# A change to a kernel

A Trainium2 kernel in raw Bass. Each change is traced through the code before it is run; then its result is given, and at the end why.

## The inputs

From the reference program:

~~~python
kernel_name = 'mk_flamingo_gated_d1_seqx_r4_231fa4'
~~~

The reference program's inputs, by name, type and shape:

~~~text
x: float32 [8, 512, 256]
ctx_1024: float32 [8, 512, 256]
g_xattn: float32 [1]
g_ffn: float32 [1]
L0_xattn_Wq: float32 [256, 256]
L0_xattn_Wkv: float32 [256, 512]
L0_xattn_Wout: float32 [256, 256]
L0_xattn_bout: float32 [256]
L0_ffn_w_red: float32 [256, 16]
L0_ffn_wg: float32 [8, 16]
L0_ffn_w1: float32 [8, 256, 1024]
L0_ffn_b1: float32 [8, 1024]
L0_ffn_w2: float32 [8, 1024, 256]
L0_ffn_b2: float32 [8, 256]
~~~

## The kernel

This version passes the check below. Parts that the changes do not touch are left out, as marked.

~~~python
from contextlib import ExitStack
import concourse.bass as bass
from concourse import mybir
F32 = mybir.dt.float32
BF16 = mybir.dt.bfloat16
I32 = mybir.dt.int32
U32 = mybir.dt.uint32
ALU = mybir.AluOpType
ACT = mybir.ActivationFunctionType
AX = mybir.AxisListType
P = 128
B, T, D = 8, 512, 256
TM = 512
KEYS = TM + T
HEADS, DH = 16, 16
QUADS = 4
HQ = HEADS // QUADS
CH = 8
PK = 16 * 2 * HQ
NB = T // P
KB = KEYS // P
KC = D // P
HALVES = 2
COLS = T + KEYS
EPS = 1e-5
SCALE = DH ** -0.5
Q_PART = (0, 0, 1, 1, 0, 2)
K_PART = (0, 1, 0, 1, 2, 0)
TERMS = len(Q_PART)
SROWS = TERMS * DH
MROWS = 2 * HQ
E, FF, GD = 8, 1024, 16
FC = FF // P
TOK = B * T
WIDE = KC * 2 * FF
# ... lines 36 to 43 left out
    def __init__(self, sem, base=0):
        self.sem, self.base, self.n = sem, base, 0
    def add(self, ins, k=1):
# ... lines 47 to 49 left out
    def wait(self, eng):
        eng.wait_ge(self.sem, self.base + self.n)
class Ring:
    def __init__(self, depth, before, names):
        self.depth, self.before = depth, before
# ... lines 55 to 65 left out
        if i >= self.depth:
            return self.start(b, kind[0]) + i - self.depth + 1
        n = self.before if kind[0] else self.n0
        back = [n - j for j in range(n) if j % self.depth == i][-1:]
        return self.start(b, kind[0]) - back[0] + 1 if back else 0
def peel(count, body):
    for p in range(count):
        body(p)
# ... lines 74 to 79 stand in the diff
        at = lambda q, lo, n: c["W1"][:, q * (NQ + NK + NV) + lo:q * (NQ + NK + NV) + lo + n]
        self.qs = [at(q, 0, NQ).rearrange("p (h n) -> p h n", h=HQ) for q in range(QUADS)]
        self.ks = [at(q, NQ, NK).rearrange("p (h n) -> p h n", h=HQ) for q in range(QUADS)]
# ... lines 83 to 88 stand in the diff
        for dst, part, lo, hi in ((ar.qs[q], Q_PART[t], 0, T), (ar.ks[q], K_PART[t], T, COLS)):
            sp.dma_start(dst[DH * t:DH * (t + 1), :, :],
                         parts_d[bass.ds(b, 1), hf, part, o:o + HQ * DH, lo:hi]
                         .rearrange("a (h d) n -> d (a h) n", h=HQ)).then_inc(ar.stk_in[q], 16)
def load_v(sp, ar, v_d, b, q):
    sp.dma_start(ar.vq[q].rearrange("p k h d -> p (k h d)"),
                 v_d[bass.ds(b, 1), :, q * 1024:(q + 1) * 1024].rearrange("a p n -> p (a n)")).then_inc(ar.v_in[q], 16)
def project(nc, c, ar, x, ctx, wq, wkv, parts_d, v_d, before):
    with ExitStack() as s:
        def sb(name, shape, dt):
            return s.enter_context(nc.sbuf_tensor(name, shape, dt))
        def sem(name):
            return s.enter_context(nc.semaphore(name))
        wq_s = sb("wq_s", [P, KC, D], F32)
        wkv_s = sb("wkv_s", [P, KC, 2 * D], F32)
        xc = [sb(f"xc{p}", [P, KB, D], F32) for p in range(2)]
        st = sb("st1", [P, NB, 6], F32)
        mv = sb("mv1", [P, NB, 2], F32)
        ve = sb("ve1", [P, NB], F32)
        rs = sb("rs1", [P, NB], F32)
        xcT = [sb(f"xcT{p}", [P, KC, KEYS], F32) for p in range(2)]
# ... lines 110 to 117 stand in the diff
        stat_done, mean_done, var_done, rstd_done, norm_done = (
            sem(n) for n in ("stat_done", "mean_done", "var_done", "rstd_done", "norm_done"))
        tr_done, tr_out = sem("tr_done"), sem("tr_out")
        qk_done, first_out, rest_out, second_out, third_out = (
            sem(n) for n in ("qk_done", "first_out", "rest_out", "second_out", "third_out"))
# ... lines 123 to 131 stand in the diff
                body(0, p, False)
            with eng.Fori(1, B // 2 - 1) as i:
                for p in range(2):
                    body(i, p, False)
            for p in range(2):
                body(B // 2 - 1, p, p == 1)
        def load(sp, b, p):
            sp.dma_start(xc[p][:, 0:NB, :], ctx[bass.ds(b, 1)].rearrange("a (n p) d -> p (a n) d", p=P)).then_inc(x_in[p], 16)
            sp.dma_start(xc[p][:, NB:KB, :], x[bass.ds(b, 1)].rearrange("a (n p) d -> p (a n) d", p=P)).then_inc(x_in[p], 16)
# ... lines 141 to 145 left out
        def fill(pool, p):
            pool.memset(vs[p][:], 1.0).then_inc(ones_set, 1)
        before(first_loads, lambda pool: fill(pool, 0))
        with nc.Block() as block:
            @block.sync
            def _(sp):
                def store(b):
                    p = b % 2
                    for hf in range(HALVES):
                        sp.wait_ge(third_out, UN * b + 3 * (hf + 1))
                        sp.wait_ge(first_out, UN * b + 3 * (hf + 1))
                        sp.dma_start(parts_d[b:b + 1, hf].rearrange("a c p n -> p (a c) n"), part[p][hf][:]).then_inc(part_st[p][hf], 16)
                    sp.wait_ge(v_out, 4 * b + 4)
                    sp.dma_start(v_d[b:b + 1].rearrange("a p n -> p (a n)"),
                                 vs[p][:].rearrange("p a b c d -> p (a b c d)")).then_inc(v_st[p], 16)
                for b in range(B):
                    if b + 2 < B:
                        sp.wait_ge(tr_done, 4 * b + 4)
                        load(sp, b + 2, b % 2)
                    store(b)
                    if b == 1:
                        for hf in range(HALVES):
                            sp.wait_ge(part_st[0][hf], 16)
                        sp.wait_ge(v_st[0], 16)
# ... lines 170 to 179 stand in the diff
                    pool.wait_ge(mean_done, b + 1)
                    pool.sem_inc(passed_pool, 1)
                    pool.tensor_scalar(ve[:], mv[:, :, 1], EPS, None, ALU.add).then_inc(var_done, 1)
                    pool.wait_ge(var_done, b + 1)
                    pool.tensor_tensor(rs[:], ve[:], c["mhalf"][:, 0:NB], ALU.pow).then_inc(rstd_done, 1)
                rstd(0)
                fill(pool, 1)
                def body(i, p, last):
                    b = 2 * i + p
                    for u in range(UN):
                        hf, k = u // 3, ORDER[u % 3]
                        pool.wait_ge(second_out, UN * b + u + 1)
                        pool.tensor_tensor(part[p][hf][:, 2, k * 512:(k + 1) * 512], rest[u % 2][:],
                                           part[p][hf][:, 1, k * 512:(k + 1) * 512], ALU.subtract).then_inc(third_out, 1)
                        if u == 1 and not last:
# ... lines 195 to 197 left out
            def _(dve):
# ... lines 199 to 208 left out
                def normalise(i, p):
                    b = 2 * i + p
                    X = xc[p][:, NB:KB, :]
                    dve.wait_ge(mean_done, b + 1)
                    dve.wait_ge(rstd_done, b + 1)
                    for n in range(NB):
                        ins = dve.tensor_scalar(X[:, n, :], X[:, n, :], mv[:, n, 0:1], rs[:, n:n + 1], ALU.subtract, ALU.mult)
                    ins.then_inc(norm_done, 1)
                def body(i, p, last):
                    b = 2 * i + p
                    after = (i + p, 1 - p)
                    for u in range(UN):
# ... lines 221 to 235 stand in the diff
                normalise(0, 0)
                batches(dve, body)
            @block.scalar
            def _(act):
# ... lines 240 to 252 stand in the diff
                    act.wait_ge(rest_out, UN * b + u + 1)
                    act.activation(part[p][hf][:, 1, k * 512:(k + 1) * 512], rest[u % 2][:], ACT.Copy).then_inc(second_out, 1)
                def body(i, p, last):
                    b = 2 * i + p
                    for u in range(UN):
                        first(i, p, u)
                        if u > 0:
                            second(i, p, u - 1)
                        if u == 2 and not last:
                            columns(b + 1, 1 - p, 0)
                            columns(b + 1, 1 - p, 1)
                    if not last:
                        columns(b + 1, 1 - p, 2)
                        columns(b + 1, 1 - p, 3)
                    second(i, p, UN - 1)
                    if isinstance(i, int) and i == 0:
                        act.wait_ge(ones_set, p + 1)
                    wait(act, v_st[p], 16 * i)
                    for t in range(4):
                        act.wait_ge(v_done, 4 * b + t + 1)
                        for n in range(2):
                            ins = act.activation(vs[p][:, :, 2 * t + n, :, 0:DH],
                                                 psV[t % 2][:, n, :].rearrange("p (q h d) -> p q h d", q=QUADS, h=HQ), ACT.Copy)
# ... lines 276 to 280 left out
            def _(pe):
                def columns(i, p, t):
                    b, half, k = 2 * i + p, t // 2, t % 2
# ... lines 284 to 287 left out
                    wait(pe, tr_out, 4 * b + t - 1)
                    for n in range(NB):
                        ins = pe.transpose(psT[t % 2][:, n * P:(n + 1) * P],
                                           xc[p][:, NB * half + n, k * P:(k + 1) * P], c["ident"][:])
                    ins.then_inc(tr_done, 1)
                def body(i, p, last):
                    b = 2 * i + p
                    after = (i + p, 1 - p)
                    pe.wait_ge(tr_out, 4 * b + 2)
                    for u in range(UN):
                        hf, k = u // 3, ORDER[u % 3]
                        if u == 1:
                            pe.wait_ge(tr_out, 4 * b + 4)
                        wait(pe, rest_out, UN * b + u - 2)
# ... lines 302 to 312 stand in the diff
                            for kc in range(KC):
# ... lines 314 to 319 stand in the diff
                batches(pe, body)
def w1_views(c, w):
    n = 2 * KC * 2 * FF
    v = c["W1"][:, w * n:(w + 1) * n].rearrange("p (k a n) -> p k a n", a=2, n=FF)
    return v[:, :, 0, :], v[:, :, 1, :], c[f"wide{w % 2}"][:].rearrange("p (k n) -> p k n", n=FF)
def load_w1(sp, c, w1, w, w1_in):
    sp.dma_start(w1_views(c, w)[2], w1[2 * w:2 * w + 2].rearrange("e (k p) n -> p (e k) n", p=P)).then_inc(w1_in[w % 2], 16)
def high_w1(act, c, w, w1_in, w1_hi):
    hi, lo, t = w1_views(c, w)
    act.wait_ge(w1_in[w % 2], 16 * (w // 2) + 16)
    act.activation(hi, t, ACT.Copy).then_inc(w1_hi, 1)
def low_w1(eng, c, w, w1_hi):
    hi, lo, t = w1_views(c, w)
    eng.wait_ge(w1_hi, w + 1)
    return eng.tensor_tensor(lo, t, hi, ALU.subtract)
# ... lines 335 to 341 stand in the diff
        def sem(name):
            return s.enter_context(nc.semaphore(name))
# ... lines 344 to 350 stand in the diff
        pk = [sb(f"pk{k}", [P, T], F32) for k in range(KC)]
        ot = [sb(f"ot{k}", [P, T], F32) for k in range(KC)]
        lc = sb("lc", [P, T // CH], F32)
        li = sb("li", [P, T // CH], F32)
        xres = sb("xres", [P, NB, D], F32)
        row = sb("row", [P, NB, ROW], F32)
        st = sb("st2", [P, NB, 6], F32)
# ... lines 358 to 360 left out
        hT = sb("hT", [P, KC, T], F32)
# ... lines 362 to 389 left out
        psA = [s.enter_context(nc.psum_tensor(f"psA{p}", [P, KEYS], F32)) for p in range(2)]
        psS = [s.enter_context(nc.psum_tensor(f"psS{p}", [P, 512], F32)) for p in range(3)]
        psO = s.enter_context(nc.psum_tensor("psO", [P, 512], F32))
# ... lines 393 to 397 left out
        row_done, row_read = sem("row_done"), sem("row_read")
# ... lines 399 to 420 left out
        def ahead(q, u, last):
            d = 1 if u < 8 else 2
            if last and q + d >= QUADS:
                return None
            return d, (2 + u // 4) % HQ, u % 4
# ... lines 426 to 428 left out
        STEPS = [(q, u) for q in range(QUADS) for u in range(16)]
        def row_names(first, last):
            for q, u in STEPS:
                if ahead(q, u, last):
# ... lines 433 to 435 left out
            if last:
                for j in TAIL_ROW.values():
                    yield "end", j
        def col_names(first, last):
            for q, u in STEPS:
                for k in range(len(banks(u // 4))):
                    yield "exp", q, u, k
                if u == SHIFT_AT and not (last and q == QUADS - 1):
                    yield "shift", q
                if not first and (q, u) in TAIL_COL:
                    yield "tail", TAIL_COL[q, u]
            if last:
                for j in TAIL_COL.values():
                    yield "end", j
        rows_r = Ring(2, PRO, row_names)
        cols_r = Ring(3, 2, col_names)
        END = (False, True)
        def iterate(eng, body):
            body(0, True, False)
            with eng.Fori(1, B - 1) as b:
                body(b, False, False)
            body(B - 1, False, True)
        with nc.Block() as block:
            @block.sync
            def _(sp):
                def load_x(b):
                    sp.dma_start(xres[:], x[bass.ds(b, 1)].rearrange("a (n p) d -> p (a n) d", p=P)).then_inc(x_in, 16)
                def send_shift(q, read):
                    sp.wait_ge(col_read, read)
                    src = mT[q % 2]
                    sp.dma_start(qs[q][SROWS:SROWS + MROWS, :, :],
                                 src[:].unsqueeze(1).to_broadcast([MROWS, HQ, T])).then_inc(shift_in, 16)
                def repack(n, q):
                    sp.wait_ge(o_out, n + 1)
                    for h in range(HQ):
                        o, r = 64 * (q % 2) + DH * h, raw[q % 2]
                        sp.dma_start(pk[q // 2][o:o + DH, :], r[32 * h:32 * h + DH, :]).then_inc(pk_in[q % 2], 16)
                        sp.dma_start(sums_d[HQ * q + h:HQ * q + h + 1, :], r[32 * h + DH:32 * h + DH + 1, :]).then_inc(pk_in[q % 2], 16)
# ... lines 474 to 476 left out
                    sp.dma_start(lc[:], sums_d.rearrange("h (c n) -> (h c) n", c=CH)).then_inc(l_in, 16)
                def spread(tb):
                    sp.wait_ge(l_inv, tb + 1)
                    sp.dma_start(inv_d.rearrange("h (c n) -> (h c) n", c=CH), li[:]).then_inc(l_st, 16)
                    sp.wait_ge(l_st, 16 * (tb + 1))
                    for k in range(KC):
                        for h in range(P // DH):
# ... lines 484 to 489 stand in the diff
                def body(b, first, last):
                    kind = (first, last)
                    for q in range(QUADS):
                        n = b * QUADS + q
                        bn, qn = (b, q + 3) if q == 0 else (b + 1, q - 1)
                        if q == 0 or not last:
                            wait(sp, col_done, cols_r.start(b, first) if q == 0 else cols_r.count(b, kind, "exp", q - 1, 15, 0))
                            load_stack(sp, ar, parts_d, bn, qn)
                            wait(sp, pv_done, 4 * n)
                            load_v(sp, ar, v_d, bn, qn)
                        if q == 1 and not first:
                            sp.wait_ge(ot_done, KC * b)
                        if not (first and q == 0):
                            repack(n - 1, (q - 1) % QUADS)
# ... lines 504 to 514 left out
                        if not (last and q == QUADS - 1):
                            send_shift((q + 1) % QUADS, cols_r.count(b, kind, "shift", q))
# ... lines 517 to 519 left out
                sp.wait_ge(pv_done, 4 * B * QUADS)
                sp.wait_ge(row_out, 16 * NB * (B - 1))
                repack(B * QUADS - 1, QUADS - 1)
                collect(B - 1)
                spread(B - 1)
# ... lines 525 to 535 left out
            def _(pool):
# ... lines 537 to 542 left out
                def divide(tb):
                    pool.wait_ge(x_in, 16 * (tb + 1))
                    pool.tensor_tensor(xres[:], xres[:], c["boutb"][:].unsqueeze(1).to_broadcast([P, NB, D]), ALU.add).then_inc(xb_done, 1)
                    pool.wait_ge(r_in, 16 * (P // DH) * KC * (tb + 1))
                    for k in range(KC):
# ... lines 548 to 554 left out
                def clear(b, kind, q, g):
                    for k, at in enumerate((0, 512) if g == 2 else (0, 2 * P)):
# ... lines 557 to 559 left out
                        pool.affine_select(out=diagonal, in_=diagonal, compare_op=ALU.is_ge, fill=0.0, base=0,
                                           pattern=[[0, HQ], [1, P]], channel_multiplier=-1).then_inc(cleared, 1)
# ... lines 562 to 570 left out
                def body(b, first, last):
                    kind = (first, last)
                    for q in range(QUADS):
# ... lines 574 to 583 left out
                            pool.wait_ge(row_out, 16 * NB * b)
                iterate(pool, body)
                divide(B - 1)
                low_w1(pool, c, 1, w1_hi).then_inc(w1_lo[1], 1)
                rstd(B - 1)
                scatter(B - 1)
                pool.wait_ge(row_out, 16 * NB * B)
            @block.vector
# ... lines 592 to 598 stand in the diff
                    dve.tensor_copy(mp[:, :, 0, :], nm[q % 2][:]).then_inc(shift_made, 1)
                    dve.wait_ge(shift_made, N_M * n + 1)
                    dve.tensor_tensor(mp[:, :, 1, :], nm[q % 2][:], mp[:, :, 0, :], ALU.subtract).then_inc(shift_made, 1)
                def inverse_sums(tb):
                    dve.wait_ge(l_in, 16 * (tb + 1))
                    dve.reciprocal(li[:], lc[:]).then_inc(l_inv, 1)
                dve.memset(ones[:], 1.0)
                dve.memset(pad[:], 0.0).then_inc(pad_set, 1)
# ... lines 607 to 615 stand in the diff
                    ps = lambda j: psA[rows_r.bank(kind, name, j)]
                    bank = lambda j: ps(j)[:, 0:NB * E].rearrange("p (n e) -> p n e", e=E)
                    def x1(n):
                        if n == 0:
                            dve.wait_ge(xb_done, tb + 1)
                        dve.wait_ge(row_done, rows_r.count(b, kind, name, n))
                        dve.tensor_tensor(row[:, n, 0:D], ps(n)[:, 0:D], xres[:, n, :], ALU.add).then_inc(row_read, 1)
                    def token():
                        dve.wait_ge(row_read, rows_r.count(b, kind, name, 3))
# ... lines 625 to 644 left out
                    def logits():
                        dve.wait_ge(row_done, rows_r.count(b, kind, name, 7))
                        dve.tensor_copy(lg[:], bank(7)).then_inc(row_read, 1)
                        dve.wait_ge(row_read, rows_r.count(b, kind, name, 7))
                        k.add(dve.tensor_reduce(lmax[:], lg[:], AX.X, ALU.max))
# ... lines 650 to 657 left out
                    def least():
                        k.wait(dve)
                        k.add(dve.tensor_reduce(cmin[:], cand[:], AX.X, ALU.min))
# ... lines 661 to 664 left out
                    def total():
                        dve.wait_ge(ex_done, tb + 1)
                        k.add(dve.tensor_reduce(esum[:], ex[:], AX.X, ALU.add))
# ... lines 668 to 673 left out
                    def ranks():
                        dve.wait_ge(row_done, rows_r.count(b, kind, name, 8))
# ... lines 676 to 678 left out
                        dve.tensor_tensor(run[:], run[:], ps(8)[:, NB * E:NB * E + E], ALU.add).then_inc(row_read, 1)
                        k.add(dve.tensor_tensor(pick[:], cumr[:], oh[:], ALU.mult))
                    def slot_sum():
                        k.wait(dve)
                        k.add(dve.tensor_reduce(slot[:], pick[:], AX.X, ALU.add))
# ... lines 684 to 694 left out
                def body(b, first, last):
                    kind = (first, last)
                    parts = None if first else tail(b - 1, b, kind, "tail")
                    assert first or len(parts) == len(TAIL_DVE)
                    for q in range(QUADS):
                        for u in range(16):
                            if u == 8 and not (last and q == QUADS - 1):
                                if q > 0:
                                    taken = cols_r.count(b, kind, "shift", q - 1)
                                else:
                                    taken = 1 if first else cols_r.count(b - 1, (False, False), "shift", QUADS - 1)
                                shift(q + 1, b * QUADS + q + 1, rows_r.count(b, kind, "max", q, 7), taken)
                            a = ahead(q, u, last)
                            if a:
                                maxima(rows_r.count(b, kind, "max", q, u), psA[rows_r.bank(kind, "max", q, u)], q + a[0], a[1], a[2])
                            if (q, u) == (0, 12) and not first:
                                inverse_sums(b - 1)
                            if not first:
                                for part, place in zip(parts, TAIL_DVE):
                                    if place == (q, u):
                                        part()
                def pad_rows():
                    dve.wait_ge(row_read, rows_r.count(B - 1, END, "end", 8))
                    dve.tensor_copy(padi[:], c["run"][0:1, :]).then_inc(pad_ready, 1)
                def tile_tables():
# ... lines 720 to 738 left out
                    k.add(dve.tensor_reduce(te[:], ge, AX.X, ALU.add))
# ... lines 740 to 742 left out
                    k.add(dve.tensor_reduce(tr[:], gs, AX.X, ALU.add))
# ... lines 744 to 752 left out
                inverse_sums(B - 1)
                parts = tail(B - 1, B - 1, END, "end")
# ... lines 755 to 765 left out
            def _(act):
                act.wait_ge(col_done, 1)
                act.activation(mT[0][:], psS[0][0:MROWS, :], ACT.Copy).then_inc(col_read, 1)
                act.wait_ge(col_done, 2)
                act.activation(c["b1T"][:], psS[1][:, 0:E * FC], ACT.Copy).then_inc(col_read, 1)
                def tail_copy(tb, b, kind, name, j):
                    if j in (4, 5):
                        act.wait_ge(col_done, cols_r.count(b, kind, name, j))
                        act.activation(hT[:, j - 4, :], psS[cols_r.bank(kind, name, j)][:], ACT.Copy).then_inc(col_read, 1)
                    if j == 6:
                        act.wait_ge(col_done, cols_r.count(b, kind, name, j))
                        act.activation(redT[:], psS[cols_r.bank(kind, name, j)][0:GD, :], ACT.Copy).then_inc(col_read, 1)
                def normal(tb, half):
                    act.wait_ge(chain, N_T * tb + C_SCAL)
                    for n in (2 * half, 2 * half + 1):
# ... lines 781 to 786 left out
                def body(b, first, last):
                    kind = (first, last)
                    for q in range(QUADS):
                        n = b * QUADS + q
                        for g in range(4):
                            for h in range(HQ):
# ... lines 793 to 799 left out
                                if u == 2 and not (first and q == 0):
# ... lines 801 to 803 left out
                                    act.activation(raw[(q - 1) % 2][:], psO[:], ACT.Copy).then_inc(o_out, 1)
                                if u == SHIFT_AT and not (last and q == QUADS - 1):
                                    qq = (q + 1) % QUADS
                                    act.wait_ge(col_done, cols_r.count(b, kind, "shift", q))
                                    wait(act, shift_in, 16 * n)
                                    act.activation(mT[qq % 2][:], psS[cols_r.bank(kind, "shift", q)][0:MROWS, :], ACT.Copy).then_inc(col_read, 1)
# ... lines 810 to 817 left out
                act.wait_ge(pv_done, 4 * B * QUADS)
                act.wait_ge(pk_in[1], PK * (2 * B - 1))
                act.activation(raw[1][:], psO[:], ACT.Copy).then_inc(o_out, 1)
                for w in range(3):
                    high_w1(act, c, w, w1_in, w1_hi)
                for half in range(2):
                    normal(B - 1, half)
                for j in (4, 5):
                    tail_copy(B - 1, B - 1, END, "end", j)
                high_w1(act, c, 3, w1_in, w1_hi)
                tail_copy(B - 1, B - 1, END, "end", 6)
                gates(B - 1)
            @block.tensor
# ... lines 831 to 841 stand in the diff
                    for i in range(NB):
                        ins = pe.matmul(ps[0:MROWS, i * P:(i + 1) * P], mp[:, i].rearrange("p a h -> p (a h)"), c["identb"][:],
                                        start=True, stop=True)
                    ins.then_inc(col_done, 1)
                def key_scores(b, kind, q, u, k):
                    wait(pe, col_read, cols_r.reused(b, kind, "exp", q, u, k))
                    ps, h = psS[cols_r.bank(kind, "exp", q, u, k)], u % HQ
                    for kb, q0, at in banks(u // 4)[k]:
                        nq = T - q0
                        ins = pe.matmul(ps[:, at:at + nq], ks[q][0:SROWS + MROWS, h, kb * P:(kb + 1) * P],
                                        qs[q][0:SROWS + MROWS, h, q0:T], start=True, stop=True)
                    ins.then_inc(col_done, 1)
                def values(n, exped, q, g, parts=(0, 1)):
# ... lines 855 to 858 left out
                    for kb, q0, at in [blocks[part] for part in parts]:
                        for h in range(HQ):
                            ins = pe.matmul(psO[32 * h:32 * h + 32, q0:T], vq[q][:, kb, h, :], pr[g % 2][:, h, at:at + T - q0],
                                            start=kb == 0, stop=kb == KB - 1)
                    if parts[-1] == 1:
                        ins.then_inc(pv_done, 1)
                def project_out(tb, b, kind, name, n):
                    pe.wait_ge(ot_done, KC * tb + KC)
                    wait(pe, row_read, rows_r.reused(b, kind, name, n))
                    ps = psA[rows_r.bank(kind, name, n)]
                    for k in range(KC):
                        ins = pe.matmul(ps[:, 0:D], ot[k][:, n * P:(n + 1) * P], c["wout"][:, k, :], start=k == 0, stop=k == KC - 1)
                    ins.then_inc(row_done, 1)
                def hidden_rows(tb, b, kind, name, j):
                    pe.wait_ge(hn_done, 2 * tb + 2)
                    wait(pe, col_read, cols_r.reused(b, kind, name, j))
                    ps, k = psS[cols_r.bank(kind, name, j)], j - 4
                    for n in range(NB):
                        ins = pe.transpose(ps[:, n * P:(n + 1) * P], xres[:, n, k * P:(k + 1) * P], c["ident"][:])
                    ins.then_inc(col_done, 1)
                def reduced(b, kind, name):
                    pe.wait_ge(col_read, cols_r.count(b, kind, name, 5))
                    wait(pe, col_read, cols_r.reused(b, kind, name, 6))
                    ps = psS[cols_r.bank(kind, name, 6)]
                    for k in range(KC):
                        ins = pe.matmul(ps[0:GD, :], c["wred"][:, k, :], hT[:, k, :], start=k == 0, stop=k == KC - 1)
                    ins.then_inc(col_done, 1)
                def logits(b, kind, name):
                    pe.wait_ge(col_read, cols_r.count(b, kind, name, 6))
                    wait(pe, row_read, rows_r.reused(b, kind, name, 7))
                    ps = psA[rows_r.bank(kind, name, 7)]
                    for n in range(NB):
                        ins = pe.matmul(ps[:, n * E:(n + 1) * E], redT[:, n * P:(n + 1) * P], c["wgT"][:], start=True, stop=True)
                    ins.then_inc(row_done, 1)
                def ranks(tb, b, kind, name):
                    pe.wait_ge(chain, N_T * tb + C_OH)
                    wait(pe, row_read, rows_r.reused(b, kind, name, 8))
                    ps = psA[rows_r.bank(kind, name, 8)]
                    o = oh[:].rearrange("p n e -> p (n e)")
                    pe.matmul(ps[:, 0:NB * E], c["before"][:], o, start=True, stop=False, skip_group_check=True)
                    for m in range(1, NB):
                        pe.matmul(ps[:, m * E:NB * E], c["onesb"][:], o[:, 0:(NB - m) * E], start=False, stop=False,
                                  skip_group_check=True)
                    for m in range(NB):
                        ins = pe.matmul(ps[:, NB * E:NB * E + E], c["onesb"][:], o[:, m * E:(m + 1) * E], start=False,
                                        stop=m == NB - 1, skip_group_check=True)
                    ins.then_inc(row_done, 1)
                def tail(tb, b, kind, name, j):
                    if j < 4:
                        project_out(tb, b, kind, name, j)
                    elif j < 6:
                        hidden_rows(tb, b, kind, name, j)
                    elif j == 6:
                        reduced(b, kind, name)
                    elif j == 7:
                        logits(b, kind, name)
# ... lines 915 to 924 stand in the diff
                def body(b, first, last):
                    kind = (first, last)
                    for q in range(QUADS):
                        n = b * QUADS + q
                        pe.wait_ge(shift_in, 16 * (n + 1))
                        for g in range(4):
                            for h in range(HQ):
# ... lines 932 to 934 left out
                                a = ahead(q, u, last)
                                if a:
                                    d, ah, i = a
                                    aq = (q + d) % QUADS
                                    if u == 8:
                                        pe.wait_ge(stk_in[aq], 16 * 2 * TERMS * (b + 1 + (q + d) // QUADS))
                                    row_scores(psA[rows_r.bank(kind, "max", q, u)], rows_r.reused(b, kind, "max", q, u), aq, ah, i)
                                if not first and (q, u) in TAIL_ROW:
                                    tail(b - 1, b, kind, "tail", TAIL_ROW[q, u])
                                if h == 1:
                                    if g == 0 and not (first and q == 0):
# ... lines 946 to 949 left out
                                        values(n - 1, exped, (q - 1) % QUADS, 3)
# ... lines 951 to 955 left out
                                if u == SHIFT_AT and not (last and q == QUADS - 1):
                                    shift_rows(n + 1, psS[cols_r.bank(kind, "shift", q)], cols_r.reused(b, kind, "shift", q))
# ... lines 958 to 960 left out
                values(B * QUADS - 1, cols_r.count(B - 1, END, "exp", QUADS - 1, 15, 0), QUADS - 1, 3)
                for j in range(9):
                    tail(B - 1, B - 1, END, "end", j)
def setup(nc, c, g_x, g_f, wout, bout, w_red, wg, first_loads, fill):
    with ExitStack() as s:
        def sb(name, shape, dt):
            return s.enter_context(nc.sbuf_tensor(name, shape, dt))
        def sem(name):
            return s.enter_context(nc.semaphore(name))
# ... lines 970 to 979 left out
        ps = s.enter_context(nc.psum_tensor("ps_setup", [P, 512], F32))
# ... lines 981 to 983 left out
        with nc.Block() as block:
# ... lines 985 to 996 left out
            def _(pool):
                pool.memset(c["ident"][:], 0.0).then_inc(built, 1)
                pool.memset(c["identb"][:], 0.0).then_inc(built, 1)
                pool.memset(c["mask_q"][:], 0.0).then_inc(built, 1)
# ... lines 1001 to 1004 left out
                for m in (c["ident"], c["identb"]):
                    pool.affine_select(out=m[:], in_=m[:], compare_op=ALU.not_equal, fill=1.0, base=0,
                                       pattern=[[-1, P]], channel_multiplier=1).then_inc(built, 1)
                pool.affine_select(out=c["mask_q"][:], in_=c["mask_q"][:], compare_op=ALU.is_ge, fill=MASKED, base=0,
# ... lines 1009 to 1017 left out
                for m in range(2):
                    pool.wait_ge(sel_set, m + 1)
                    pool.affine_select(out=v, in_=v, compare_op=ALU.not_equal, fill=1.0, base=-SROWS - HQ * m,
                                       pattern=[[-1, HQ]], channel_multiplier=1).then_inc(sel_set, 1)
                pool.wait_ge(sel_set, 3)
                pool.wait_ge(norm_done, 1)
                pool.tensor_tensor(wn2[:], wn[:], c["half"][0:E, 0:1], ALU.pow).then_inc(norm_done, 1)
                fill(pool)
            @block.vector
            def _(dve):
                dve.memset(c["half"][:], 0.5)
# ... lines 1029 to 1037 left out
                dve.tensor_reduce(wn[:], wsq[:], AX.X, ALU.add).then_inc(norm_done, 1)
# ... lines 1039 to 1051 left out
                dve.tensor_copy(c["wgT"][:], ps[0:GD, 0:E])
# ... lines 1053 to 1057 left out
            def _(pe):
                pe.wait_ge(scaled, 1)
                pe.wait_ge(built, 7)
                pe.transpose(ps[0:GD, 0:E], wgn[:], c["ident"][0:E, 0:E]).then_inc(tr, 1)
def experts(nc, c, b2, rows_d, out):
    out_d = out.rearrange("b t d -> (b t) d")
    U = 4
    with ExitStack() as s:
        def sb(name, shape, dt):
            return s.enter_context(nc.sbuf_tensor(name, shape, dt))
        def sem(name):
            return s.enter_context(nc.semaphore(name))
# ... lines 1070 to 1076 left out
        hh = [sb(f"hh{p}", [P, KC, 2, P], BF16) for p in range(2)]
# ... lines 1078 to 1081 left out
        psT = [s.enter_context(nc.psum_tensor(f"fT{p}", [P, 512], F32)) for p in range(2)]
        psH = [s.enter_context(nc.psum_tensor(f"fH{p}", [P, 4, P], F32)) for p in range(4)]
        psY = [s.enter_context(nc.psum_tensor(f"fY{p}", [P, 512], F32)) for p in range(2)]
# ... lines 1085 to 1103 left out
        with nc.Block() as block:
# ... lines 1105 to 1131 left out
            def _(act):
                def high(i, r):
                    act.wait_ge(tr_done, U * i + r + 1)
                    act.activation(hh[r % 2][:, :, 0, :], psT[r % 2][:, 0:D].rearrange("p (k n) -> p k n", k=KC),
                                   ACT.Copy).then_inc(hi_out, 1)
# ... lines 1137 to 1153 left out
            def _(dve):
# ... lines 1155 to 1158 left out
                def low(i, r):
                    dve.wait_ge(hi_out, U * i + r + 1)
                    dve.tensor_tensor(hh[r % 2][:, :, 1, :], psT[r % 2][:, 0:D].rearrange("p (k n) -> p k n", k=KC),
                                      hh[r % 2][:, :, 0, :], ALU.subtract).then_inc(lo_out, 1)
                def split_g(i, r, j):
                    half, p = slice(4 * j, 4 * j + 4), r % 2
                    n = 2 * (U * i + r) + j + 1
                    dve.wait_ge(g_done, n)
                    dve.tensor_copy(gh[p][:, half, :], g[p][:, half, :]).then_inc(ghi_done, 1)
                    dve.wait_ge(ghi_done, n)
                    dve.tensor_tensor(gl[p][:, half, :], g[p][:, half, :], gh[p][:, half, :], ALU.subtract).then_inc(glo_done, 1)
# ... lines 1170 to 1201 left out
            def _(pe):
                def rows_T(i, r):
                    pe.wait_ge(hn_done, U * i + r + 1)
                    for k in range(KC):
                        ins = pe.transpose(psT[r % 2][:, k * P:(k + 1) * P], hn[r % 2][:, k * P:(k + 1) * P], c["ident"][:])
                    ins.then_inc(tr_done, 1)
                def hidden(r, j):
                    p = r % 2
                    for k in range(4):
                        f, n = 4 * j + k, 0
                        for kc in range(KC):
                            for a, b in ((0, 0), (0, 1), (1, 0)):
                                n += 1
                                ins = pe.matmul(psH[2 * p + j][:, k, :], own[p][:, kc, a, f * P:(f + 1) * P],
                                                hh[p][:, kc, b, :], start=n == 1, stop=n == 3 * KC)
# ... lines 1217 to 1247 left out
def build(nc, x, ctx_1024, g_xattn, g_ffn, wq, wkv, wout, bout, w_red, wg, w1, b1, w2, b2, out):
    parts_d = nc.dram_tensor("qk_parts", (B, HALVES, 3, P, COLS), BF16, kind="Internal").ap()
    v_d = nc.dram_tensor("v_quads", (B, P, QUADS * KB * HQ * 32), F32, kind="Internal").ap()
# ... lines 1251 to 1253 left out
    with ExitStack() as s:
        c = {}
        for name, shape, dt in (("ident", [P, P], F32), ("identb", [P, P], BF16), ("mask_q", [P, P], BF16),
                                ("before", [P, P], BF16), ("onesb", [P, P], BF16),
                                ("mhalf", [P, NB], F32), ("half", [P, 1], F32), ("eiota", [P, NB, E], F32),
                                ("run", [P, E], F32), ("base", [P, E], F32), ("tokf", [P, NB], F32),
                                ("wred", [P, KC, GD], F32), ("wout", [P, KC, D], F32), ("boutb", [P, D], F32), ("wgT", [GD, E], F32),
                                ("tgf", [P, 1], F32), ("tf", [1, TILES], F32), ("b1T", [P, E * FC], F32), ("tile_e", [1, TILES], I32), ("tile_w", [1, TILES], I32), ("tile_r", [1, TILES], I32)):
# ... lines 1262 to 1267 stand in the diff
        c["W2"] = s.enter_context(nc.sbuf_tensor("W2", [P, E * FC * 2 * D], BF16))
        for p in range(2):
            c[f"wide{p}"] = s.enter_context(nc.sbuf_tensor(f"wide{p}", [P, HQ * 1024], F32))
        attend(nc, c, ar, x, w1, b1, w2, parts_d, v_d, sums_d, inv_d, rows_d)
        experts(nc, c, b2, rows_d, out)
_INS = ['x', 'ctx_1024', 'g_xattn', 'g_ffn', 'L0_xattn_Wq', 'L0_xattn_Wkv', 'L0_xattn_Wout', 'L0_xattn_bout',
        'L0_ffn_w_red', 'L0_ffn_wg', 'L0_ffn_w1', 'L0_ffn_b1', 'L0_ffn_w2', 'L0_ffn_b2']
def kernel(**inputs):
# ... lines 1276 to 1285 left out
    out = nc.dram_tensor("out_0_dram", (B, T, D), _mybir.dt.float32, kind="ExternalOutput").ap()
# ... lines 1287 to 1289 left out
~~~

## The check

Each version is built for the chip and then run in the instruction-level simulator with its race detector on. The run must end, and the outputs must be finite and agree with the reference within bounds. A version can fail by a data race, a semaphore race, a deadlock, NaN or inf, wrong values, a read of memory that it has not written, or a refusal by the build. The simulator fills memory that was never written with NaN and refuses most reads of bytes that still belong to an earlier tile.

## Change 1, to the kernel above

~~~diff
--- before.py
+++ after.py
@@ -74,6 +74,17 @@
 def wait(eng, sem, value):
     if not isinstance(value, int) or value > 0:
         eng.wait_ge(sem, value)
+EARLY = 12
+def place(w):
+    return w // 16, w // NB % HQ, w % NB
+def row_products(pe, c, ar, ps, q, h, i):
+    nk = TM + (i + 1) * P
+    mine = ar.qs[q][0:SROWS, h, i * P:(i + 1) * P]
+    pe.matmul(ps[:, 0:TM], mine, ar.ks[q][0:SROWS, h, 0:TM], start=True, stop=True)
+    pe.matmul(ps[:, TM:nk], mine, ar.ks[q][0:SROWS, h, TM:nk], start=True, stop=False)
+    return pe.matmul(ps[:, nk - P:nk], c["identb"][:], c["mask_q"][:], start=False, stop=True)
+def row_maximum(dve, c, ps, q, h, i):
+    return dve.tensor_reduce(c[f"nm{q % 2}"][:, i, h:h + 1], ps[:, 0:TM + (i + 1) * P], AX.X, ALU.max, negate=True)
 class Arena:
     def __init__(self, s, nc, c):
         NQ, NK, NV = HQ * T, HQ * KEYS, KB * HQ * 32 * 2
@@ -83,6 +94,13 @@
         self.vq = [at(q, NQ + NK, NV).bitcast(F32).rearrange("p (k h d) -> p k h d", k=KB, h=HQ) for q in range(QUADS)]
         self.stk_in = [s.enter_context(nc.semaphore(f"stk_in{q}")) for q in range(QUADS)]
         self.v_in = [s.enter_context(nc.semaphore(f"v_in{q}")) for q in range(QUADS)]
+        self.part_st = [[s.enter_context(nc.semaphore(f"part_st{p}{h}")) for h in range(HALVES)] for p in range(2)]
+        self.v_st = [s.enter_context(nc.semaphore(f"v_st{p}")) for p in range(2)]
+    def wait_stores(self, sp):
+        for p in range(2):
+            for hf in range(HALVES):
+                sp.wait_ge(self.part_st[p][hf], 16 * (B // 2))
+            sp.wait_ge(self.v_st[p], 16 * (B // 2))
 def load_stack(sp, ar, parts_d, b, q):
     hf, o = divmod(q * HQ * DH, P)
     for t in range(TERMS):
@@ -110,8 +128,11 @@
         part = [[sb(f"part{p}{h}", [P, 3, COLS], BF16) for h in range(HALVES)] for p in range(2)]
         rest = [sb(f"rest{p}", [P, T], F32) for p in range(2)]
         vs = [sb(f"vs{p}", [P, QUADS, KB, HQ, 32], F32) for p in range(2)]
-        psT = [s.enter_context(nc.psum_tensor(f"psT{p}", [P, 512], F32)) for p in range(2)]
-        psQ = [s.enter_context(nc.psum_tensor(f"psQ{p}", [P, 512], F32)) for p in range(3)]
+        pairT = s.enter_context(nc.psum_tensor("pairT", [P, 1024], F32))
+        pairQ = s.enter_context(nc.psum_tensor("pairQ", [P, 1024], F32))
+        psT = [pairT[:, p * 512:(p + 1) * 512] for p in range(2)]
+        psQ = [pairQ[:, 0:512], pairQ[:, 512:1024], s.enter_context(nc.psum_tensor("psQ2", [P, 512], F32))[:]]
+        psE = (pairT, pairQ)
         psV = [s.enter_context(nc.psum_tensor(f"psV{p}", [P, 2, D], F32)) for p in range(2)]
         w_in = sem("w_in")
         x_in = [sem(f"x_in{p}") for p in range(2)]
@@ -123,9 +144,15 @@
         v_done, v_out = sem("v_done"), sem("v_out")
         ones_set = sem("ones_set")
         passed_pool, passed_dve = sem("passed_pool1"), sem("passed_dve1")
-        part_st = [[sem(f"part_st{p}{h}") for h in range(HALVES)] for p in range(2)]
-        v_st = [sem(f"v_st{p}") for p in range(2)]
+        part_st, v_st = ar.part_st, ar.v_st
+        early_done, early_read = sem("early_done"), sem("early_read")
         UN = 3 * HALVES
+        BY_UNIT = {u: (u - 1,) for u in range(1, UN)}
+        BY_VALUE = {0: (5, 6), 1: (7, 8), 2: (9, 10), 3: (11,)}
+        def early_bank(w):
+            return 0 if w < UN - 1 else (w - UN + 2) % 2
+        def early_freed(w):
+            return {UN - 1: 0, UN: UN - 1}.get(w, w if w < UN - 1 else w - 1)
         ORDER = (1, 0, 2)
         def batches(eng, body):
             for p in range(2):
@@ -170,10 +197,6 @@
                     if 1 <= b < 4:
                         load_stack(sp, ar, parts_d, 0, b - 1)
                         load_v(sp, ar, v_d, 0, b - 1)
-                for p in range(2):
-                    for hf in range(HALVES):
-                        sp.wait_ge(part_st[p][hf], 16 * (B // 2))
-                    sp.wait_ge(v_st[p], 16 * (B // 2))
             @block.gpsimd
             def _(pool):
                 def rstd(b):
@@ -221,15 +244,24 @@
                         hf, k = u // 3, ORDER[u % 3]
                         dve.wait_ge(first_out, UN * b + u + 1)
                         wait(dve, third_out, UN * b + u - 1)
-                        dve.scalar_tensor_tensor(rest[u % 2][:], psQ[u % 3][:], SCALE if k == 0 else 1.0,
+                        dve.scalar_tensor_tensor(rest[u % 2][:], psQ[u % 3], SCALE if k == 0 else 1.0,
                                                  part[p][hf][:, 0, k * 512:(k + 1) * 512], ALU.mult, ALU.subtract).then_inc(rest_out, 1)
                         if u == 0 and not last:
                             moments(*after)
                         if u == 3 and not last:
                             normalise(*after)
+                        if last:
+                            for w in BY_UNIT.get(u, ()):
+                                early(w)
+                    if last:
+                        for w in range(UN - 1, EARLY):
+                            early(w)
                     if isinstance(i, int) and i == 0:
                         select(2 * p)
                         select(2 * p + 1)
+                def early(w):
+                    dve.wait_ge(early_done, w + 1)
+                    row_maximum(dve, c, psE[early_bank(w)], *place(w)).then_inc(early_read, 1)
                 def select(q):
                     dve.tensor_copy(ar.ks[q][SROWS:SROWS + MROWS], c["sel"][SROWS:SROWS + MROWS, :].unsqueeze(2).to_broadcast([MROWS, HQ, KEYS]))
                 moments(0, 0)
@@ -240,13 +272,13 @@
                 def columns(b, p, t):
                     act.wait_ge(tr_done, 4 * b + t + 1)
                     half, k = t // 2, t % 2
-                    act.activation(xcT[p][:, k, half * 512:(half + 1) * 512], psT[t % 2][:], ACT.Copy).then_inc(tr_out, 1)
+                    act.activation(xcT[p][:, k, half * 512:(half + 1) * 512], psT[t % 2], ACT.Copy).then_inc(tr_out, 1)
                 def first(i, p, u):
                     b, hf, k = 2 * i + p, u // 3, ORDER[u % 3]
                     act.wait_ge(qk_done, UN * b + u + 1)
                     if u % 3 == 0:
                         wait(act, part_st[p][hf], 16 * i)
-                    act.activation(part[p][hf][:, 0, k * 512:(k + 1) * 512], psQ[u % 3][:], ACT.Copy,
+                    act.activation(part[p][hf][:, 0, k * 512:(k + 1) * 512], psQ[u % 3], ACT.Copy,
                                    scale=SCALE if k == 0 else 1.0).then_inc(first_out, 1)
                 def second(i, p, u):
                     b, hf, k = 2 * i + p, u // 3, ORDER[u % 3]
@@ -302,11 +334,14 @@
                         for kc in range(KC):
                             w = wq_s[:, kc, hf * P:(hf + 1) * P] if k == 0 else wkv_s[:, kc, hf * P:(hf + 1) * P]
                             cols = slice(TM, KEYS) if k == 0 else slice((k - 1) * 512, k * 512)
-                            ins = pe.matmul(psQ[u % 3][:], w, xcT[p][:, kc, cols], start=kc == 0, stop=kc == KC - 1)
+                            ins = pe.matmul(psQ[u % 3], w, xcT[p][:, kc, cols], start=kc == 0, stop=kc == KC - 1)
                         ins.then_inc(qk_done, 1)
                         if u in (2, 5) and not last:
                             columns(*after, u - 2 - u // 5)
                             columns(*after, u - 1 - u // 5)
+                        if last:
+                            for w in BY_UNIT.get(u, ()):
+                                early(w)
                     for t in range(4):
                         wait(pe, v_out, 4 * b + t - 1)
                         for n in range(2):
@@ -314,6 +349,16 @@
                                 ins = pe.matmul(psV[t % 2][:, n, :], xcT[p][:, kc, (2 * t + n) * P:(2 * t + n + 1) * P],
                                                 wkv_s[:, kc, D:2 * D], start=kc == 0, stop=kc == KC - 1)
                         ins.then_inc(v_done, 1)
+                        if last:
+                            for w in BY_VALUE[t]:
+                                early(w)
+                def early(w):
+                    if w == 0:
+                        pe.wait_ge(ar.stk_in[0], 16 * 2 * TERMS)
+                    if w == UN - 1:
+                        pe.wait_ge(rest_out, UN * B)
+                    wait(pe, early_read, early_freed(w))
+                    row_products(pe, c, ar, psE[early_bank(w)], *place(w)).then_inc(early_done, 1)
                 for t in range(4):
                     columns(0, 0, t)
                 pe.wait_ge(w_in, 32)
@@ -335,7 +380,7 @@
 def attend(nc, c, ar, x, w1, b1, w2, parts_d, v_d, sums_d, inv_d, rows_d):
     N_M = 2
     N_T = 17
-    PRO = 6 * HQ
+    PRO = 6 * HQ - EARLY
     with ExitStack() as s:
         def sb(name, shape, dt):
             return s.enter_context(nc.sbuf_tensor(name, shape, dt))
@@ -344,7 +389,7 @@
         qs, ks, vq, stk_in, v_in = ar.qs, ar.ks, ar.vq, ar.stk_in, ar.v_in
         pr = [c[f"wide{p}"][:].rearrange("p (h n) -> p h n", h=HQ) for p in range(2)]
         stage = [sb(f"stage{p}", [P, FC * D // 2], F32) for p in range(2)]
-        nm = [sb(f"nm{p}", [P, NB, HQ], F32) for p in range(2)]
+        nm = [c[f"nm{p}"] for p in range(2)]
         mp = sb("mp", [P, NB, 2, HQ], BF16)
         mT = [sb(f"mT{p}", [MROWS, T], BF16) for p in range(2)]
         raw = [sb(f"raw{p}", [P, T], F32) for p in range(2)]
@@ -484,6 +529,7 @@
                             o = P // DH * k + h
                             sp.dma_start(hT[DH * h:DH * (h + 1), k, :], inv_d[o:o + 1, :].to_broadcast([DH, T])).then_inc(r_in, 16)
                 sp.dma_start(b1n, b1.rearrange("e (c p) -> (e c) p", p=P)).then_inc(bias_in, 16)
+                ar.wait_stores(sp)
                 send_shift(0, 1)
                 sp.wait_ge(pad_set, 2)
                 sp.dma_start(rows_d[DUMMY:DUMMY + P, :], pad[:]).then_inc(dummy_out, 16)
@@ -592,7 +638,7 @@
             def _(dve):
                 def maxima(filled, ps, q, h, i):
                     dve.wait_ge(row_done, filled)
-                    dve.tensor_reduce(nm[q % 2][:, i, h:h + 1], ps[:, 0:TM + (i + 1) * P], AX.X, ALU.max, negate=True).then_inc(row_read, 1)
+                    row_maximum(dve, c, ps, q, h, i).then_inc(row_read, 1)
                 def shift(q, n, read, taken):
                     dve.wait_ge(row_read, read)
                     wait(dve, col_done, taken)
@@ -607,9 +653,9 @@
                 dve.wait_ge(pad_set, 1)
                 dve.memset(pad[:, D + 3:D + 4].bitcast(I32), NOTOK).then_inc(pad_set, 1)
                 for w in range(PRO):
-                    maxima(w + 1, psA[w % 2], w // 16, w // NB % HQ, w % NB)
-                    if w == 15:
-                        shift(0, 0, 16, 0)
+                    maxima(w + 1, psA[w % 2], *place(EARLY + w))
+                    if EARLY + w == 15:
+                        shift(0, 0, w + 1, 0)
                 def tail(tb, b, kind, name):
                     k = Count(chain, N_T * tb)
                     bc = lambda a: a.unsqueeze(2).to_broadcast([P, NB, E])
@@ -831,11 +877,7 @@
             def _(pe):
                 def row_scores(ps, reused, q, h, i):
                     wait(pe, row_read, reused)
-                    nk = TM + (i + 1) * P
-                    mine = qs[q][0:SROWS, h, i * P:(i + 1) * P]
-                    pe.matmul(ps[:, 0:TM], mine, ks[q][0:SROWS, h, 0:TM], start=True, stop=True)
-                    pe.matmul(ps[:, TM:nk], mine, ks[q][0:SROWS, h, TM:nk], start=True, stop=False)
-                    pe.matmul(ps[:, nk - P:nk], c["identb"][:], c["mask_q"][:], start=False, stop=True).then_inc(row_done, 1)
+                    row_products(pe, c, ar, ps, q, h, i).then_inc(row_done, 1)
                 def shift_rows(n, ps, reused):
                     pe.wait_ge(shift_made, N_M * (n + 1))
                     wait(pe, col_read, reused)
@@ -915,10 +957,11 @@
                     else:
                         ranks(tb, b, kind, name)
                 for w in range(PRO):
-                    if w % 16 == 0:
-                        pe.wait_ge(stk_in[w // 16], 16 * 2 * TERMS)
-                    row_scores(psA[w % 2], w - 1, w // 16, w // NB % HQ, w % NB)
-                    if w == 19:
+                    q, h, i = place(EARLY + w)
+                    if (h, i) == (0, 0):
+                        pe.wait_ge(stk_in[q], 16 * 2 * TERMS)
+                    row_scores(psA[w % 2], w - 1, q, h, i)
+                    if EARLY + w == 19:
                         shift_rows(0, psS[0], 0)
                 pe.wait_ge(bias_in, 16)
                 pe.transpose(psS[1][:, 0:E * FC], b1n, c["ident"][0:E * FC, 0:E * FC]).then_inc(col_done, 1)
@@ -1262,6 +1305,8 @@
             c[name] = s.enter_context(nc.sbuf_tensor(name, shape, dt))
         c["W1"] = s.enter_context(nc.sbuf_tensor("W1", [P, E * KC * 2 * FF], BF16))
         ar = Arena(s, nc, c)
+        for p in range(2):
+            c[f"nm{p}"] = s.enter_context(nc.sbuf_tensor(f"nm{p}", [P, NB, HQ], F32))
         c["sel"] = s.enter_context(nc.sbuf_tensor("sel", [P, HQ], BF16))
         project(nc, c, ar, x, ctx_1024, wq, wkv, parts_d, v_d,
                 lambda first_loads, fill: setup(nc, c, g_xattn, g_ffn, wout, bout, w_red, wg, first_loads, fill))
~~~

### Trace

1. The diff, in order.
   - `EARLY`, `place`, `row_products`, `row_maximum` are added. They touch `ar.qs`, `ar.ks`, `identb`, `mask_q`, `nm{q%2}`.
   - `Arena` now owns `part_st` and `v_st`, and gains `wait_stores`.
   - `psT` and `psQ[0:2]` become slices of `pairT` and `pairQ`; `psE` names the pairs.
   - `early_done`, `early_read`, `BY_UNIT`, `BY_VALUE`, `early_bank`, `early_freed` are added.
   - The closing store waits leave SP in `project`.
   - DVE and PE gain `early(w)` in the last batch. ACT loses some `[:]`.
   - In `attend`, `PRO` falls from 24 to 12, `nm` comes from `c`, `ar.wait_stores(sp)` follows the `b1n` load, and the row prologue starts at `EARLY`.
   - `build` allocates `nm0` and `nm1`.

2. PSUM space: `pairT` 2 banks, `pairQ` 2, `psQ2` 1, `psV` 2, which makes 7, with `ps_setup` 8. Previously 2+3+2+1 was also 8. Each product of `row_products` writes at most 512 fp32 columns in one bank: columns 0:512 the first, 512:nk the second. The second bank's mask product has `start=False` after a `start=True` that covers its columns. Legal.

3. Early schedule. `BY_UNIT` gives w=0..4 at u=1..5; `BY_VALUE` gives 5,6 | 7,8 | 9,10 | 11. Pairs: w=0..4 use `pairT`, 5 `pairQ`, 6 `pairT`, 7 `pairQ`, 8 `pairT`, 11 `pairQ`. Needed `early_read` values: w=1 needs 1, w=4 needs 4, w=5 is the first on its pair and needs 0, w=6 follows w=4 and needs 5, w=7 follows 5 and needs 6, w=11 follows 9 and needs 10. `early_freed` yields 1, 4, 0, 5, 6, 10. All match.

4. Is `pairT` still being read by ACT when w=0 writes it? For b=7, PE passes `pe.wait_ge(tr_out, 4 * b + 4)`, 32, at u=1, before its `early(0)`. All 32 column copies are then complete, and no `columns` runs when `last`. For `pairQ`, w=5 waits `rest_out` at 48; each `rest_out` follows the `first_out` of its unit, so both readers have finished. These two closings hold.

5. Does the early work deadlock? PE's `early(3)` at u=4 waits `early_read` 3, which DVE gives with w=2 after its u=3 subtraction. That needs `qk_done` of u=3, already issued. PE's w=5 waits for DVE's u=5 subtraction; ahead of that DVE only has w=3, which PE issued at u=4. `v_out` comes from ACT, which never waits on an early semaphore. PE at w=0 also waits `stk_in[0]` at 16·2·6=192; SP's `load_stack(..., 0, 0)` at b=1 issues 12 DMAs of 16. No cycle.

6. Prologue counts. `place(12)` is (0,3,0), and w=3 reaches (0,3,3), so `shift(0, 0, 4, 0)` follows the 16th maximum of quad 0. PE reaches `EARLY + w == 19` at w=7 and waits `shift_made`; DVE's shift at w=3 needs only `row_read` 4. The q=1 stack wait falls on w=4 and q=2 on w=20, beyond range: `PRO`=12 ends at place(23)=(1,1,3). 24 maxima in all, as before. `PRO` is even, so bank parity is kept. `nm0` is written in `project` under the same name in `c` and read in `attend`.

7. The moved waits. Removed from the end of `project`'s SP block: `sp.wait_ge(part_st[p][hf], 16 * (B // 2))` and the `v_st` wait. The last SP work there is `store(7)`, which issues DMAs from `part[1][0]`, `part[1][1]` and `vs[1]`, ending in `.then_inc(v_st[p], 16)`. After it nothing on SP waits for that count until `ar.wait_stores(sp)` in `attend`. ACT's `wait(act, v_st[p], 16 * i)` at i=3 covers only b=5's store. So the stores of batch 7 can still be reading SBUF when the block ends. The Trainium skill's DMA page says that DMA completion is known only through its full semaphore count; an engine rendezvous is not that.

8. Do those source buffers get reused? `project`'s `ExitStack` closes, freeing `part` and `vs`, before `W2`, `wide*` and `attend`'s tensors are allocated. Offsets from the common base, per partition: `wq_s` 2048, `wkv_s` 4096, `xc` 2·8192, small ones about 160, `xcT` 2·8192, giving `part` at about 39072. Four parts of 3·1536·2=9216 bytes reach 75936, `rest` 80032, `vs0` 96416, `vs1` 96416 to 112800. New layout: `W2` 65536, `wide` to 98304, `stage` 2·4096 to 106496, `mp` 64 bytes at 106496, `mT` 2·1024 to 108608, `raw` 2·2048 to 112704. Hence `mp`, `mT`, `raw` lie inside the old `vs1`, and `W2` and `wide` lie over the old `part`. Padding of the small tensors moves this by tens of bytes only. This supposes freed addresses are handed out again in order, as the `ExitStack` scoping is meant to do.

9. Is the first write there ordered after the stores? `shift(0, 0, w + 1, 0)` on DVE executes `dve.tensor_copy(mp[:, :, 0, :], ...)` with `mp` in `vs1`'s bytes. Its chain: `row_read` 4, `taken` 0, and before that `row_done` 1..4 from PE. PE's first four products wait only on `row_read` of earlier prologue rows; the `stk_in[1]` wait is at w=4 and concerns a load made at b=2. DVE's only other wait is `pad_set`, from its own memset. None of them descends from `v_st[1]`. ACT's `mT[0]` copy follows `col_done` 1, which descends from `shift_made`, again with no SP link.

10. Does the wait on SP protect them indirectly? It gates `send_shift(0, 1)` and later DMAs, so stacks and `shift_in` consumers are covered. `mp` and `mT[0]`, however, are produced before `send_shift`, which itself waits for `col_read` 1. What the fence gates is downstream of the writes it would have to precede. The `b1n` load also precedes it; its destination is defined on left-out lines.

11. Timing in passing: `vs1` holds 16384·128 = 2 MiB, about 5 µs plus about 2 µs of completion, behind the second `part` store. Four 1024-wide maxima take about 4 µs, so DVE can genuinely overwrite bytes still being read.

12. Weighing. The early pipeline closes on `rest_out`, `tr_out` and `early_read`. The open fault is DVE's write of `mp`, then ACT's of `mT[0]`, against the DMA read of `vs[1]` for batch 7, ordered by nothing on any schedule. Wrong values could follow, but the unordered pair should be met first, in the first microseconds of `attend`. The forecast is a data race.

Verdict before the run: it fails with a data race (chance of passing: 12 in 100).

### Result

The version read memory that it had not written, or went out of bounds.

~~~text
RuntimeError: Attempt to read data for sbuf tensor vs1 (id: 48) accessed memory that's potentially conflicting with
  - mp (line 386, 
~~~

## Trying a fix

Steps 7 to 9 found this: `vs1` (id 48) is still source of batch 7's store when `mp`, built at line 386 by `sb`, takes its bytes. The message is cut there. All batch 7 stores must land before `project` frees them; one SP fence covers every later writer.

~~~diff
--- before.py
+++ after.py
@@ -198,4 +198,5 @@
                         load_stack(sp, ar, parts_d, 0, b - 1)
                         load_v(sp, ar, v_d, 0, b - 1)
+                ar.wait_stores(sp)
             @block.gpsimd
             def _(pool):
@@ -530,5 +531,4 @@
                             sp.dma_start(hT[DH * h:DH * (h + 1), k, :], inv_d[o:o + 1, :].to_broadcast([DH, T])).then_inc(r_in, 16)
                 sp.dma_start(b1n, b1.rearrange("e (c p) -> (e c) p", p=P)).then_inc(bias_in, 16)
-                ar.wait_stores(sp)
                 send_shift(0, 1)
                 sp.wait_ge(pad_set, 2)
~~~

SP now reaches the end of `project` only after all six store semaphores hold 64, so `vs` and `part` are no longer read when `mp`, `mT` or `W2` take their bytes. The twelve early products stay beside the last stores. SP issues its stack loads first and the stores need no later SP work, so no cycle arises. Counts and space are unchanged. What remains is a fault in the shortened prologue, perhaps on left-out lines, that this one hid. Chance of passing: 88 in 100.

The patched version passed the check.

The run confirms that with the waits back in `project` the check passes; neither hunk was run alone, and no chip ran it. The fault that the try still feared in the shortened prologue did not show in this run. The try names only the stores of batch 7; for those of batch 6 too, on SP nothing else waits for `part_st[0]` or `v_st[0]` to reach 64, and `ar.wait_stores(sp)` covers both. The fault is cured with more order than needed: "must land before `project` frees them" is too strong, since landing before the first write over those bytes suffices. The overlap of the final stores with `attend`'s prologue is given up. Waits on DVE before `shift(0, 0, w + 1, 0)` and before each other first writer might keep it.

## Why change 1 failed

The deciding rule is the Trainium skill's DMA page: only the full semaphore count shows that a DMA has completed. Before the change the same bytes were reused too, but the `part_st` and `v_st` waits closed SP's program in `project`, ahead of the end of its block and so ahead of all of `attend`. A chip could store bytes of `mp` as values of batch 7 (not run).

The trace in hindsight. Steps 7 to 10 found the cause and the exact pair. Step 12 went wrong: "the unordered pair should be met first" was taken to mean a race report. The check as printed also "refuses most reads of bytes that still belong to an earlier tile". Two different tensors share these bytes, and the late access is a read under the old name. The memory check therefore had to be weighed against the race detector, and the step did not weigh it.

Step 11 calls the maxima "Four 1024-wide". From `place(12)` to `place(15)`, `TM + (i + 1) * P` gives 640, 768, 896 and 1024, or 3328 elements. At one per cycle and 0.96 GHz that is about 3.5 µs before fixed costs.

Step 8 places `wide` over the old `part`, but its end also reaches `vs0` and `vs1`, and by the same layout both `stage` buffers lie in `vs1`. Those overlaps needed listing, though their first writes are mostly left out. The patched version needs no such list, because its waits come before all of them.

Step 9 says that the `mT[0]` copy has "no SP link". There is one: PE reaches `shift_rows` at w=7 behind its `stk_in[1]` wait at w=4, and SP issued that load at b=2. The load was issued before `store(7)`, so it orders nothing after that store and the conclusion stands.

To carry over. When a change moves DMA-store waits past the end of an allocation scope, lay out the old and new tensors in bytes and check that every first write over a store's source is ordered after that store, for example by a wait for its full count, whichever engine makes it. If the overlap is between two tensors, weigh the memory-ownership check as well as the race detector.
